# A change to a kernel

A Trainium2 kernel in raw Bass. Each change is traced through the code before it is run; then its result is given, and at the end why.

## The inputs

The reference program's inputs, by name, type and shape:

~~~text
L0_attn_x: float32 [2, 2048, 256]
L0_attn_Wq: float32 [256, 256]
L0_attn_Wk: float32 [256, 256]
L0_attn_Wv: float32 [256, 256]
L0_attn_Wo: float32 [256, 256]
L0_ffn_rhs: float32 [256, 256]
~~~

## The kernel

This version passes the check below. Parts that the changes do not touch are left out, as marked.

~~~python
from contextlib import ExitStack
import concourse.bass as bass
from concourse import mybir
ALU = mybir.AluOpType
ACT = mybir.ActivationFunctionType
AX = mybir.AxisListType
F32 = mybir.dt.float32
BF16 = mybir.dt.bfloat16
P = 128
HEADS = 16
LN_EPS = 1e-5
INT8_MAX = 127.0
TINY = 1e-12
NEG = -1.0e30
ROUND = 1.5 * 2.0 ** 23
HG = 4
CH = 512
TPC = CH // P
# ... lines 19 to 22 left out
MAX_SLOTS = 2
PAIR = 2
def at_least(eng, sem, value):
    if not isinstance(value, int) or value > 0:
        eng.wait_ge(sem, value)
# ... lines 28 to 34 left out
def build(nc, x, wq, wk, wv, wo, ffn, out):
    B, T, D = x.shape
    DH = D // HEADS
    SCALE = float(DH) ** -0.5
    GROUPS = B * HEADS // HG
    CHUNKS = T // CH
    TILES = T // P
    HALVES = D // P
    GR = HG * DH
# ... lines 44 to 46 left out
    STEPS = [(c, kb) for c in range(CHUNKS) for kb in range(TPC * (c + 1))]
    NS = len(STEPS)
    FIRST = [STEPS.index((c, 0)) for c in range(CHUNKS)]
    LAST = [FIRST[c] + TPC * (c + 1) - 1 for c in range(CHUNKS)]
    ITEMS = [(i, b, min(CH, P * (i + 1) - CH * b), h)
             for i in range(TILES) for b in range(i // TPC + 1) for h in range(HG // PAIR)]
    NI = len(ITEMS)
    ITEM_COLS = [PAIR * w for _, _, w, _ in ITEMS]
# ... lines 55 to 58 left out
    OWN = 8
    AHEAD = NI - OWN
    EARLY = [c for c in range(CHUNKS) if LAST_ITEM[c] < AHEAD]
    LATE = [c for c in range(CHUNKS) if LAST_ITEM[c] >= AHEAD]
    KIND = ["steady"] * (GROUPS - 2) + ["full", "last"]
    STREAM = dict(
        steady=[(0, n) for n in range(AHEAD, NI)] + [(1, n) for n in range(AHEAD)],
        full=[(0, n) for n in range(AHEAD, NI)] + [(1, n) for n in range(NI)],
        last=[])
    ENDS = B * CHUNKS
    HALF = CH // 2
# ... lines 70 to 85 stand in the diff
                    amax=at["norm"] + 2 * at["gap"], lscale=at["norm"] + 3 * at["gap"], qscale=at["norm"] + 4 * at["gap"],
                    round=at["norm"] + 5 * at["gap"], stats2_0=at["mean2"], stats2_1=at["mean2"] + at["gap"],
                    aggr2=at["mean2"] + 2 * at["gap"], norm2_0=at["norm2"], norm2_1=at["norm2"] + at["gap"])
    SOON_DUE = [dict(steps_of(mean=3, norm=8, mean2=25, norm2=29, gap=1), project0=0, project1=1, rstd1=7, to_int=14, turn=15,
                     product=17, residual2=18, rstd2=28, store=31),
                dict(steps_of(mean=14, norm=19, mean2=31, norm2=35, gap=1), project0=2, project1=3, rstd1=18, to_int=25, turn=26,
# ... lines 92 to 105 stand in the diff
    QW = P // QUADS
    LAG = 2
    LOAD, READ, READ_FROM = 256, 2.5, 340
    PE_END = dict(project0=2048, project1=2048, product=1024, turn=800)
    DVE_END = dict(residual=1650, stats1_0=1000, stats1_1=1000, aggr1=850, norm1_0=1060, norm1_1=1060, amax=1630, lscale=850,
                   qscale=1700, round=1060, stats2_0=1000, stats2_1=1000, aggr2=850, norm2_0=1060, norm2_1=1060)
    def quota(stream, g):
        made = lambda m: PAIR * (max(ITEM_COLS[m] // PAIR, LOAD) + (LOAD if ITEMS[m][1] == ITEMS[m][0] // TPC else 0))
        read = lambda m: READ_FROM + READ * ITEM_COLS[m]
        work = lambda k, parts: sum(cost * len(soon_due(NS * g + k, part)) for part, cost in parts.items())
        def place(pace, early):
            at, done, free, seen, n, out = 0, 0, [0] * MAX_SLOTS, 0, 0, []
            for k, (c, kb) in enumerate(STEPS):
                out.append([])
                for j in range(HG):
                    at += max(CH - skip(c, kb), LOAD)
                    if n < len(stream) and free[n % MAX_SLOTS] <= at + early and seen * pace <= at:
                        at = max(at, free[n % MAX_SLOTS]) + made(stream[n][1])
                        done = max(done, at) + read(stream[n][1])
# ... lines 125 to 129 left out
                done = max(done, at if work(k, DVE_END) else 0) + work(k, DVE_END)
# ... lines 131 to 135 left out
        place = STREAM[KIND[g]].index((on, LAST_ITEM[c]))
        return min(NS - 1, min(k for k in range(NS) if QUOTA[g][k][-1] > place) + 1)
    TURNS = [[(turn_after(g, 0, c), 0, c) for c in LATE] + [(turn_after(g, 1, c), 1, c) for c in EARLY]
             for g in range(GROUPS - 1)] + [[(1 + n, 0, c) for n, c in enumerate(LATE)]]
    for turns in TURNS:
        assert all(k + 3 < FIRST[c] for k, on, c in turns if not on) and turns == sorted(turns, key=lambda t: t[0])
    STACKS_AT = [0, 1, 8, 16]
# ... lines 143 to 156 stand in the diff
    BANKS = 3
    def bank_order():
        order = [("first",)]
        for g in range(GROUPS):
            for k in range(NS):
                order += [("score", g, k, j) for j in range(HG)]
                for part in ("product", "turn", "project0", "project1"):
# ... lines 164 to 166 left out
    USE = bank_order()
    score_use = lambda g, k, j: USE["score", g, k, j]
    maxima_use = lambda g, c: USE.get(("maxima", g, c), 0)
    bank_of = lambda use: use % BANKS
# ... lines 171 to 179 left out
    with ExitStack() as ctx:
        sb = lambda name, shape, dt: ctx.enter_context(nc.sbuf_tensor(name, shape, dt))
        sem = lambda name: ctx.enter_context(nc.semaphore(name))
        ps_max = ctx.enter_context(nc.psum_tensor("ps_max", [P, PAIR * MAX_SLOTS, CH], F32))
        ps_score = ctx.enter_context(nc.psum_tensor("ps_score", [P, BANKS, CH], F32))
        ps_acc = ctx.enter_context(nc.psum_tensor("ps_acc", [P, CH], F32))
        ident = sb("ident", [P, P], F32)
# ... lines 187 to 189 left out
        wT = sb("wT", [P, 4, HALVES, D], F32)
        ffn_q = sb("ffn_q", [P, HALVES, D], BF16)
# ... lines 192 to 206 left out
        accS = sb("accS", [P, 2, CH], F32)
        EYE = 2 * DH
        V_words = V[:, :, :, :].rearrange("p g t r -> p (g t r)")
        end_words = sb("end_slots", [P, 6 * TPC * D], F32)
        W = TPC * D
# ... lines 212 to 241 left out
        made = sem("constants_set")
        room = [(end_words[:, :], 6), (V_words, 6)]
        pieces_of_room = [(buf, n * W) for buf, size in room for n in range(size)]
        slot = lambda m, n, shape, dt, off=0: words(pieces_of_room[SLOT[m] * 3 + n][0],
                                                    pieces_of_room[SLOT[m] * 3 + n][1] + off, shape, dt)
        o_in = lambda m: slot(m, 0, (HALVES, CH), F32)
        inv_in = lambda m: slot(m, 1, (HALVES, CH), F32)
        work = lambda m: slot(m, 2, (TPC, D), F32)
        hid = lambda m: slot(m, 1, (TPC, D), F32)
        hq = lambda m: slot(m, 0, (TPC, D), BF16)
# ... lines 252 to 266 stand in the diff
        stats = sb("stats", [P, SLOTS, 2, TPC, 6], F32)
        moments = sb("moments", [P, SLOTS, 2, TPC, 2], F32)
        var_eps = sb("var_eps", [P, SLOTS, 2, TPC], F32)
        rstd = sb("rstd", [P, SLOTS, 2, TPC], F32)
        minus_half = sb("minus_half", [P, TPH], F32)
        amax3 = sb("amax3", [P, SLOTS, TPC], F32)
        lscale = sb("lscale", [P, SLOTS, TPC], F32)
        linv = sb("linv", [P, SLOTS, TPC], F32)
        slot_sems = lambda name: [sem(f"{name}{n}") for n in range(SLOTS)]
        e_sums, e_back = slot_sems("sums_in"), slot_sems("inverses_out")
        e_in, e_x, e_out = slot_sems("outputs_in"), slot_sems("tokens_in"), slot_sems("results_out")
        e_rec = sem("sums_inverted")
        e_on = sem("outputs_normalised")
        e_y = sem("projected")
        e_res = sem("residual_added")
# ... lines 282 to 286 left out
        e_hq = sem("integers")
        e_turn = sem("integers_turned")
        e_take = sem("turned_copied")
        e_prod = sem("product_in_psum")
        e_scaled = sem("product_scaled")
        e_res2 = sem("second_residual")
        e_half = sem("half_set")
# ... lines 294 to 299 stand in the diff
        s_set = sem("ones_set")
        s_vg = sem("values_in")
        s_low = sem("block_maxima_set")
        s_piece = sem("max_buffer_written")
        s_reduced = sem("max_buffer_read")
        s_comb = sem("head_maxima")
        s_st = sem("score_bank_written")
        s_exp = sem("score_bank_read")
        s_pv = sem("steps_done")
        s_accS = sem("acc_copied")
        s_masked = sem("diagonals_masked")
        s_ost = [sem(f"heads_stored{n}") for n in range(2)]
        s_ms = sem("max_split")
        SL = 16 * len(Q_TERMS)
        OST = 16 * (HG + 1)
        SPLIT = 4
# ... lines 316 to 321 left out
        with nc.Block() as block:
            @block.sync
            def _(sp):
                def load_stack(q, p, c, stack, src, terms, done):
                    for t, a in enumerate(terms):
                        sp.dma_start(stack[DH * t:DH * t + DH, p, c, :, :],
                                     src[a, bass.ds((2 * q + p) * GR, GR), c * CH:c * CH + CH]
                                     .rearrange("(j d) n -> d j n", d=DH)).then_inc(done, 16)
# ... lines 330 to 332 left out
                def load_max_rows(g, p, c):
                    sp.wait_ge(s_ms, splits(g, c))
# ... lines 335 to 337 left out
                def store_heads(g, c):
                    sp.wait_ge(s_accS, CHUNKS * g + c + 1)
                    for j in range(HG):
                        sp.dma_start(heads_out[bass.ds(g * GR + j * DH, DH), c * CH:c * CH + CH],
                                     accS[EYE * j:EYE * j + DH, c % 2, :]).then_inc(s_ost[c % 2], 16)
                    sp.dma_start(row_sums[c, bass.ds(g * HG, HG), :],
                                 accS[DH:P:EYE, c % 2, :]).then_inc(s_ost[c % 2], 16)
                def group(g):
                    q, p = divmod(g, 2)
                    nq, np_ = divmod(g + 1, 2)
                    if g:
                        sp.wait_ge(s_st, score_use(g, 0, 0))
                    for k in range(NS):
                        for at, on, c in TURNS[g]:
# ... lines 352 to 358 stand in the diff
                        if k in STACKS_AT and 0 < g < GROUPS - 1:
                            load_stacks(nq, np_, STACKS_AT.index(k))
                        end_parts(NS * g + k)
                def end_parts(k):
                    for m in chunks_due(k, "sums_in"):
                        sums_in(m)
                    for m in chunks_due(k, "sums_back"):
                        sums_back(m)
                    for m in chunks_due(k, "load"):
                        load(m)
                    for e in due(k, "store"):
                        store_result(e)
# ... lines 371 to 375 left out
                def store_parts(n):
                    b, c = divmod(n, CHUNKS)
                    for u in range(QK_UNITS):
                        sp.wait_ge(part3, QK_UNITS * n + u + 1)
# ... lines 380 to 382 left out
                for n, w in enumerate((wq, wk, wv, wo, ffn)):
                    sp.dma_start(w_nat[:, n], w.rearrange("(h p) m -> p h m", p=P)).then_inc(w_in[n], 16)
# ... lines 385 to 387 left out
                for n in range(XCHUNKS):
# ... lines 389 to 394 left out
                    if n < CHUNKS:
                        sp.wait_ge(stored[n % 2], 16 * QK_UNITS * (n // 2 + 1))
# ... lines 397 to 399 left out
                sp.wait_ge(e_wo_set, 2)
                for j in range(HG):
                    r = P - GR + j * DH
                    sp.dma_start(wo_last[EYE * j:EYE * j + DH, :], wT[r:r + DH, 3, HALVES - 1, :]).then_inc(e_wo, 16)
                for n in range(2):
                    sp.wait_ge(stored[n], 16 * QK_UNITS * XCHUNKS // 2)
                place = lambda m: (m // CHUNKS, m % CHUNKS * CH)
# ... lines 407 to 413 stand in the diff
                        r, n = b * HEADS + h * (HEADS // HALVES), half_rows(m, h)
                        sp.dma_start(inv_in(m)[0:n, h, :], row_inv[m % CHUNKS, r:r + n // DH, :].unsqueeze(1)
                                     .broadcast_to([n // DH, DH, CH])).then_inc(e_in[SLOT[m]], 16)
                        sp.dma_start(o_in(m)[0:n, h, :], heads_out[r * DH:r * DH + n, t0:t0 + CH])\
                            .then_inc(e_in[SLOT[m]], 16)
                    sp.dma_start(work(m), x[b, t0:t0 + CH, :].rearrange("(t p) d -> p t d", p=P))\
                        .then_inc(e_x[SLOT[m]], 16)
                def sums_of(rows, m):
# ... lines 422 to 428 stand in the diff
                def sums_back(m):
                    sp.wait_ge(e_rec, 2 * (m + 1))
                    sp.dma_start(sums_of(row_inv, m), sums[0:sum_rows(m), SLOT[m], :]).then_inc(e_back[SLOT[m]], 16)
                def store_result(e):
                    m, s = divmod(e, 2)
                    b, t0 = place(m)
                    sp.wait_ge(e_norm[1], TPH * (e + 1))
                    sp.dma_start(out[b, t0 + s * HALF:t0 + s * HALF + HALF, :].rearrange("(t p) d -> p t d", p=P),
                                 half_of(work(m), s)).then_inc(e_out[SLOT[m]], 16)
                for g in range(GROUPS):
                    group(g)
# ... lines 440 to 446 stand in the diff
            def _(pe):
                def turn_x(n, h):
                    if h == 0:
                        pe.wait_ge(x_in[n % 2], 16 * (n // 2 + 1))
                        at_least(pe, x_copied_1, n)
                    else:
                        pe.wait_ge(x_copied_0, n + 1)
# ... lines 454 to 506 left out
                def front():
# ... lines 508 to 513 left out
                    done = 0
                    for n in range(XCHUNKS):
                        for u in range(UNITS_X):
# ... lines 517 to 531 left out
                            done = FRONT_QUOTA[n][u]
                        if n == FRONT_TURN:
                            turn_first_maxima()
                def product(bank, w, stack, moving, quads=True, stop=True):
# ... lines 536 to 559 left out
                def turn_maxima(g, c):
                    pe.wait_ge(s_comb, event(g, c) + 1)
                    use = maxima_use(g, c)
# ... lines 563 to 565 left out
                def values(g, k):
                    c, kb = STEPS[k]
                    s = skip(c, kb)
                    pe.wait_ge(s_exp, score_use(g, k, HG - 1) + 1)
# ... lines 570 to 573 left out
                    if kb == TPC * c:
                        pe.wait_ge(s_vg, CHUNKS * g + c + 1)
# ... lines 576 to 579 left out
                def group(g):
# ... lines 581 to 583 left out
                    for k, (c, kb) in enumerate(STEPS):
# ... lines 585 to 589 left out
                        for j in range(HG):
                            use = score_use(g, k, j)
                            at_least(pe, s_exp, use - BANKS + 1)
                            product(ps_score[:, bank_of(use), :], CH - s, KS[:, p, kb // TPC, j, kb % TPC * P:kb % TPC * P + P],
                                    QS[0:KROWS, p, c, j, s:CH]).then_inc(s_st, 1)
# ... lines 595 to 608 left out
                                turn_maxima(g + on, tc)
                def soon_parts(k):
                    for e in soon_due(k, "product"):
                        m, s = divmod(e, 2)
                        use = USE["product", e]
                        pe.wait_ge(s_exp, max(USE["turn", e] + 1, use - BANKS + 1))
                        for t in range(TPH):
                            at = s * HALF + t * P
                            for h in range(HALVES):
                                y = tiled(ps_score[:, bank_of(use), t * D:t * D + D], hqT(m)[:, h, at:at + P], ffn_q[:, h, :],
                                          h)
                        y.then_inc(s_st, 1)
                    for e in soon_due(k, "turn"):
                        m, s = divmod(e, 2)
                        use = USE["turn", e]
                        pe.wait_ge(e_hq, e + 1)
                        pe.wait_ge(s_exp, use - BANKS + 1)
                        for t in range(TPH):
                            for h in range(HALVES):
                                y = pe.transpose(ps_score[:, bank_of(use), :].bitcast(BF16)
                                                 [:, h * HALF + t * P:h * HALF + t * P + P],
                                                 half_of(hq(m), s)[:, t, h * P:h * P + P], ident_b[:, :])
                        y.then_inc(s_st, 1)
                    for t in range(TPH):
                        for e in soon_due(k, f"project{t}"):
                            m, s = divmod(e, 2)
                            use, at = USE[f"project{t}", e], s * HALF + t * P
                            pe.wait_ge(e_on, HALVES * (m + 1))
                            pe.wait_ge(s_exp, use - BANKS + 1)
                            for h in range(HALVES):
                                y = tiled(ps_score[:, bank_of(use), 0:D], o_in(m)[:, h, at:at + P], wT[:, 3, h, :], h)
                            y.then_inc(s_st, 1)
                def tiled(out, stack, moving, h):
                    for r in range(0, P, QW):
                        y = pe.matmul(out[r:r + QW], stack[:, r:r + QW], moving, start=h == 0, stop=h == HALVES - 1)
                    return y
                def end_parts(k):
                    for e in late_due(k, "product"):
                        m, s = divmod(e, 2)
                        pe.wait_ge(e_take, late(e) + 1)
                        at_least(pe, e_scaled, TPH * late(e))
                        for t in range(TPH):
                            for h in range(HALVES):
                                at = s * HALF + t * P
                                y = tiled(ps_max[:, 3, t * D:t * D + D], hqT(m)[:, h, at:at + P], ffn_q[:, h, :], h)
                        y.then_inc(e_prod, 1)
                    for e in late_due(k, "turn"):
                        m, s = divmod(e, 2)
                        pe.wait_ge(e_hq, e + 1)
                        at_least(pe, e_take, late(e))
                        for t in range(TPH):
                            for h in range(HALVES):
# ... lines 661 to 719 stand in the diff
                    act.wait_ge(x_turned, 2 * n + h + 1)
                    if h == 0:
                        at_least(act, v_proj, 2 * (n - 1))
                    act.copy(xT[:, n % 2, h, :], ps_acc[:, :]).then_inc((x_copied_0, x_copied_1)[h], 1)
                def first_part(n, u):
                    q = QK_UNITS * n + u
                    act.wait_ge(proj, q + 1)
                    if u == 0:
                        at_least(act, stored[n % 2], 16 * QK_UNITS * (n // 2))
                    act.copy(parts[:, n % 2, u, 0, :], ps_score[:, u % 3, :]).then_inc(part1, 1)
# ... lines 730 to 740 left out
                def take_first_maxima():
                    act.wait_ge(s_st, 1)
                    act.mul(neg_max[:, 0:len(EARLY), :],
                            ps_score[0:NM, 0, 0:len(EARLY) * P].rearrange("p (c n) -> p c n", n=P), -1.0).then_inc(s_exp, 1)
# ... lines 745 to 755 left out
                                copy_x(n + 1, u // 2)
                        if n == FRONT_TURN:
                            take_first_maxima()
                def take_maxima(g, c):
                    use = maxima_use(g, c)
                    act.wait_ge(s_st, use + 1)
                    at_least(act, s_ms, splits(g - 1, c))
# ... lines 763 to 769 stand in the diff
                        w = CH - skip(c, kb)
                        for j in range(HG):
                            use = score_use(g, k, j)
                            act.wait_ge(s_st, use + 1)
                            if j == 0:
                                at_least(act, s_pv, NS * g + k - 3)
                            act.activation(PR[:, k % 4, j, 0:w], ps_score[:, bank_of(use), 0:w], ACT.Exp,
                                           scale=SCALE).then_inc(s_exp, 1)
# ... lines 778 to 784 left out
                def soon_parts(k):
                    for e in soon_due(k, "product"):
                        m, s = divmod(e, 2)
                        use = USE["product", e]
                        act.wait_ge(s_st, use + 1)
                        for t in range(TPH):
                            at = s * TPH + t
                            y = act.activation(work(m)[:, at, :], ps_score[:, bank_of(use), t * D:t * D + D], ACT.Identity,
                                               scale=lscale[:, SLOT[m], at:at + 1])
                        y.then_inc(s_exp, 1)
                    for e in soon_due(k, "turn"):
                        m, s = divmod(e, 2)
                        use = USE["turn", e]
                        act.wait_ge(s_st, use + 1)
# ... lines 799 to 801 left out
                    for t in range(TPH):
                        for e in soon_due(k, f"project{t}"):
                            m, s = divmod(e, 2)
                            use = USE[f"project{t}", e]
                            act.wait_ge(s_st, use + 1)
                            act.copy(half_of(hid(m), s)[:, t, :], ps_score[:, bank_of(use), 0:D]).then_inc(s_exp, 1)
                def end_parts(k):
                    for e in late_due(k, "take"):
                        m, s = divmod(e, 2)
                        act.wait_ge(e_turn, late(e) + 1)
                        act.copy(hqT(m)[:, :, s * HALF:s * HALF + HALF],
                                 ps_max[:, 2, :].bitcast(BF16)[:, 0:HALVES * HALF].rearrange("p (h n) -> p h n", h=HALVES))\
                            .then_inc(e_take, 1)
                    for e in due(k, "to_int"):
                        m, s = divmod(e, 2)
                        act.wait_ge(e_q, QSTEPS * (e + 1))
                        if e < SOON_HALVES:
                            act.wait_ge(s_st, USE["project1", 2 * m + 1] + 1)
                        else:
                            act.wait_ge(e_y, TPH * late(2 * m + 2))
                        act.activation(half_of(hq(m), s), half_of(work(m), s), ACT.Copy, bias=-ROUND).then_inc(e_hq, 1)
# ... lines 823 to 830 left out
            def _(dve):
# ... lines 832 to 834 left out
                def item(g, n, before=0):
                    i, b, w, h = ITEMS[n]
                    use, slot_at = item_use(g, n), n % MAX_SLOTS * PAIR
# ... lines 838 to 882 left out
                def front():
# ... lines 884 to 887 left out
                    done = 0
                    for n in range(XCHUNKS):
                        for u in range(UNITS_X):
                            for m in range(done, FRONT_QUOTA[n][u]):
                                item(0, m)
                            done = FRONT_QUOTA[n][u]
# ... lines 894 to 909 left out
                def invert_sums(m):
                    z = SLOT[m]
                    dve.wait_ge(e_sums[z], 16 * (nth(m)))
                    rows = sums[0:sum_rows(m), z, :]
                    dve.tensor_scalar(rows, rows, TINY, None, ALU.max).then_inc(e_rec, 1)
                    dve.wait_ge(e_rec, 2 * m + 1)
                    dve.reciprocal(rows, rows).then_inc(e_rec, 1)
# ... lines 917 to 924 left out
                def stats_of(src, e, which, t):
                    at = e % 2 * TPH + t
                    dve.bn_stats(stats[:, SLOT[e // 2], which, at, :], src[:, at, :]).then_inc(e_stat[which], 1)
                def moments_of(e, which):
                    z = SLOT[e // 2]
                    dve.wait_ge(e_stat[which], TPH * (e + 1))
                    for t in range(e % 2 * TPH, e % 2 * TPH + TPH):
                        dve.bn_aggr(moments[:, z, which, t, :], stats[:, z, which, t, :]).then_inc(e_mom[which], 1)
                def norm(dst, src, e, which, t):
                    z, at = SLOT[e // 2], e % 2 * TPH + t
                    dve.wait_ge(e_rstd[which], 2 * (e + 1))
                    dve.tensor_scalar(dst[:, at, :], src[:, at, :], moments[:, z, which, at, 0:1], rstd[:, z, which, at:at + 1],
                                      ALU.subtract, ALU.mult).then_inc(e_norm[which], 1)
                rows_of = lambda e: slice(e % 2 * TPH, e % 2 * TPH + TPH)
                def largest(e):
                    m, s = divmod(e, 2)
                    dve.wait_ge(e_norm[0], TPH * (e + 1))
                    dve.tensor_reduce(amax3[:, SLOT[m], rows_of(e)], half_of(hid(m), s), AX.X, ALU.max,
                                      apply_absolute_value=True).then_inc(e_q, 1)
                def scales(e):
                    z, rows = SLOT[e // 2], rows_of(e)
# ... lines 946 to 949 left out
                    dve.reciprocal(linv[:, z, rows], lscale[:, z, rows]).then_inc(e_q, 1)
                def scaled(e):
                    m = e // 2
                    dve.wait_ge(e_q, QSTEPS * e + 3)
                    for t in range(e % 2 * TPH, e % 2 * TPH + TPH):
                        dve.tensor_scalar(work(m)[:, t, :], hid(m)[:, t, :], linv[:, SLOT[m], t:t + 1], INT8_MAX,
                                          ALU.mult, ALU.min).then_inc(e_q, 1)
                def rounded(e):
                    m, s = divmod(e, 2)
# ... lines 959 to 978 stand in the diff
                    for t in range(TPH):
                        for e in due(k, f"stats2_{t}"):
                            dve.wait_ge(e_res2, e + 1)
                            stats_of(hid(e // 2), e, 1, t)
                    for e in due(k, "aggr2"):
                        moments_of(e, 1)
                    for e in late_due(k, "scale"):
                        m, s = divmod(e, 2)
                        dve.wait_ge(e_prod, late(e) + 1)
                        for t in range(TPH):
                            at = s * TPH + t
                            dve.scalar_tensor_tensor(out=work(m)[:, at, :], in0=ps_max[:, 3, t * D:t * D + D],
                                                     scalar=lscale[:, SLOT[m], at:at + 1], in1=ffn_scale[:, :],
                                                     op0=ALU.mult, op1=ALU.mult).then_inc(e_scaled, 1)
# ... lines 993 to 1003 left out
                    for e in due(k, "residual"):
                        m, s = divmod(e, 2)
                        if s == 0:
                            dve.wait_ge(e_x[SLOT[m]], 16 * nth(m))
                        if e < SOON_HALVES:
                            dve.wait_ge(s_exp, USE["project1", e] + 1)
                            y = half_of(hid(m), s)
                        else:
                            dve.wait_ge(e_y, TPH * (late(e) + 1))
                            y = ps_max[:, s, :].rearrange("p (t d) -> p t d", d=D)
                        dve.tensor_tensor(half_of(work(m), s), y, half_of(work(m), s), ALU.add).then_inc(e_res, 1)
                    for t in range(TPH):
                        for e in due(k, f"stats1_{t}"):
                            dve.wait_ge(e_res, e + 1)
# ... lines 1018 to 1023 stand in the diff
                    end_parts(k)
            @block.gpsimd
            def _(pool):
                def constants():
                    pool.memset(ident[:, :], 0.0).then_inc(made, 1)
                    pool.memset(ones[:, :], 1.0).then_inc(made, 1)
                    pool.memset(mask_q[:, :], 0.0).then_inc(made, 1)
                    pool.wait_ge(made, 3)
                    pool.affine_select(out=ident[:, :], in_=ident[:, :], compare_op=ALU.not_equal, fill=1.0,
                                       base=0, pattern=[[-1, P]], channel_multiplier=1).then_inc(made, 1)
                    pool.wait_ge(made, 4)
                    pool.tensor_copy(ident_b[:, :], ident[:, :]).then_inc(ready, 1)
# ... lines 1036 to 1042 left out
                def values_in(g, r):
                    pool.tensor_copy(VG[:, TPC * r:TPC * r + TPC, :, 0:DH],
                                     V[:, bass.ds(g, 1), TPC * r:TPC * r + TPC, :]
                                     .rearrange("p g t (j d) -> p (g t) j d", d=DH)).then_inc(s_vg, 1)
                def mask(g, k):
                    pool.wait_ge(s_exp, score_use(g, k, HG - 1) + 1)
                    block = PR[:, k % 4, :, 0:P]
                    pool.affine_select(out=block, in_=block, compare_op=ALU.is_ge, fill=0.0, base=0,
                                       pattern=[[0, HG], [1, P]], channel_multiplier=-1).then_inc(s_masked, 1)
                def split_maxima(g, c, use, n=1):
                    done = splits(g, c) - SPLIT
                    at_least(pool, s_mrow[c], 16 * PARTS * g)
                    pool.wait_ge(s_exp, use + 1)
                    pool.tensor_copy(max_parts[:, c:c + n, 0, :], neg_max[:, c:c + n, :]).then_inc(s_ms, 1)
                    pool.wait_ge(s_ms, done + 1)
                    pool.tensor_tensor(max_rest[:, c:c + n, :], neg_max[:, c:c + n, :], max_parts[:, c:c + n, 0, :],
                                       ALU.subtract).then_inc(s_ms, 1)
                    pool.wait_ge(s_ms, done + 2)
                    pool.tensor_copy(max_parts[:, c:c + n, 1, :], max_rest[:, c:c + n, :]).then_inc(s_ms, 1)
                    pool.wait_ge(s_ms, done + 3)
# ... lines 1063 to 1079 left out
                def rstds(e, which):
                    z, rows = SLOT[e // 2], slice(e % 2 * TPH, e % 2 * TPH + TPH)
# ... lines 1082 to 1087 left out
                def end_parts(k):
                    for e in due(k, "rstd2"):
                        rstds(e, 1)
                    for e in due(k, "residual2"):
                        m, s = divmod(e, 2)
                        if e < SOON_HALVES:
                            pool.wait_ge(s_exp, USE["product", e] + 1)
                            for t in range(s * TPH, s * TPH + TPH):
                                pool.tensor_tensor(work(m)[:, t, :], work(m)[:, t, :], ffn_scale[:, :], ALU.mult)\
                                    .then_inc(e_wide, 1)
                            pool.wait_ge(e_wide, TPH * (e + 1))
                        else:
                            pool.wait_ge(e_scaled, TPH * (late(e) + 1))
                        pool.tensor_tensor(half_of(hid(m), s), half_of(work(m), s), half_of(hid(m), s), ALU.add)\
                            .then_inc(e_res2, 1)
                    for e in due(k, "rstd1"):
                        rstds(e, 0)
                    for m in chunks_due(k, "outputs"):
                        z = SLOT[m]
                        pool.wait_ge(e_in[z], 2 * 16 * HALVES * (nth(m)))
                        for h in range(HALVES):
                            rows = o_in(m)[0:half_rows(m, h), h, :]
                            pool.tensor_tensor(rows, rows, inv_in(m)[0:half_rows(m, h), h, :], ALU.mult).then_inc(e_on, 1)
# ... lines 1111 to 1151 left out
~~~

## The check

Each version is built for the chip and then run in the instruction-level simulator with its race detector on. The run must end, and the outputs must be finite and agree with the reference within bounds. A version can fail by a data race, a semaphore race, a deadlock, NaN or inf, wrong values, a read of memory that it has not written, or a refusal by the build. The simulator fills memory that was never written with NaN and refuses most reads of bytes that still belong to an earlier tile. The race detector takes semaphore waits and drains, with what follows from them, as order. Queue order serves between TensorE's matmuls and transposes, except in the row-tile case below; on another engine it does not order a compute instruction's write after an earlier compute instruction's read, whatever the distance. It also counts as data races, when nothing orders them, two engines on one PSUM bank and 32-partition quadrant, reads included; two matmuls from different row tiles of one tiling mode into one bank and quadrant; and two Pool instructions in which different Q7 cores both read or both write the same 16 partitions, the cores being counted from each operand's start partition. A wait on an engine's compute instruction covers its earlier compute instructions. Most reads of SBUF or PSUM bytes last written under another tensor's name are refused, padding included.

## Change 1, to the kernel above

~~~diff
--- before.py
+++ after.py
@@ -70,16 +70,19 @@
     TPH = HALF // P
     SOON = 3
     SOON_HALVES = 2 * SOON
-    SLOT = [0, 1, 0, 1, 2, 3, 0, 2]
+    SLOT = [0, 1, 0, 1, 2, 3, 0, 1]
     SLOTS = 4
     ALL = GROUPS * NS
     LAST_GROUP = (GROUPS - 1) * NS
     SOON_START = [NS * (GROUPS // B - 1 + m) + 26 for m in range(SOON)]
-    CHUNK_START = SOON_START + [LAST_GROUP + k for k in (2, 15, 24, 35, 38)]
-    HALF_START = [at for at in SOON_START for s in range(2)] + \
-        [LAST_GROUP + k for k in (2, 5, 15, 17, 24, 26, 35, 37)] + [ALL + 1, ALL + 2]
-    SOON_CHUNK_DUE = dict(sums_in=-17, sums_back=-14, load=-7, outputs=-2)
-    CHUNK_DUE = dict(sums_in=-9, sums_back=-7, load=-6, outputs=-2)
+    JOINED = range(CHUNKS, ENDS)
+    COPIED = [LAST_GROUP + FIRST[c] + 1 for c in range(1, CHUNKS)] + [ALL - 1]
+    HALF_START = [at for at in SOON_START for s in range(2)] + [LAST_GROUP, LAST_GROUP + 2] + \
+        [at for k in COPIED[:-1] for at in (k + 2, k + 4)] + [ALL + 1, ALL + 2]
+    soon_chunk = lambda at: dict(sums_in=at - 17, sums_back=at - 14, load=at - 7, outputs=at - 2)
+    CHUNK_DUE = [soon_chunk(at) for at in SOON_START] + [
+        {part: LAST_GROUP + k for part, k in zip(("sums_in", "sums_back", "load", "outputs"), at)}
+        for at in ((-16, -13, -11, -4), (-14, -11, -6, 1), (-13, -9, 2, 8), (-8, -4, 6, 14), (5, 9, 21, 29))]
     def steps_of(**at):
         return dict(residual=at["mean"], stats1_0=at["mean"] + at["gap"], stats1_1=at["mean"] + 2 * at["gap"],
                     aggr1=at["mean"] + 3 * at["gap"], norm1_0=at["norm"], norm1_1=at["norm"] + at["gap"],
@@ -92,14 +95,15 @@
                      product=28, residual2=29, rstd2=34, store=37)]
     LATE_DUE = dict(steps_of(mean=2, norm=4, mean2=11, norm2=13, gap=0), project0=0, project1=1, rstd1=3, to_int=6, turn=7,
                     take=7, product=8, scale=9, residual2=10, rstd2=12, store=14)
-    LAST_DUE = dict(steps_of(mean=1, norm=3, mean2=10, norm2=12, gap=0), rstd1=2, to_int=5, turn=6, take=6, product=7, scale=8,
-                    residual2=9, rstd2=11, store=13)
-    DUE = [SOON_DUE[e % 2] if e < SOON_HALVES else LATE_DUE if e < 2 * ENDS - 2 else LAST_DUE for e in range(2 * ENDS)]
+    JOIN_DUE = dict(LATE_DUE, project0=-2, project1=-2, spread=0, normalise=0, finish=1)
+    DUE = [SOON_DUE[e % 2] if e < SOON_HALVES else JOIN_DUE if e // 2 in JOINED else LATE_DUE for e in range(2 * ENDS)]
     DONE_AT = max(HALF_START[e] + max(DUE[e].values()) for e in range(2 * ENDS))
     def due(k, part):
         return [e for e in range(2 * ENDS) if part in DUE[e] and HALF_START[e] + DUE[e][part] == k]
     def chunks_due(k, part):
-        return [m for m in range(ENDS) if CHUNK_START[m] + (SOON_CHUNK_DUE if m < SOON else CHUNK_DUE)[part] == k]
+        return [m for m in range(ENDS) if CHUNK_DUE[m][part] == k]
+    def joins_due(k):
+        return [m for m in JOINED if HALF_START[2 * m] - 1 == k]
     soon_due = lambda k, part: [e for e in due(k, part) if e < SOON_HALVES]
     late_due = lambda k, part: [e for e in due(k, part) if e >= SOON_HALVES]
     QUADS = 4
@@ -143,14 +147,17 @@
     XCHUNKS = B * CHUNKS
     UNITS_X, QK_UNITS = 6, 4
     FRONT_TURN = XCHUNKS - 2
+    STACK_LAG = 2
     FRONT_QUOTA, n, seen = [], 0, 0
     for m in range(XCHUNKS):
         FRONT_QUOTA.append([])
         for u in range(UNITS_X):
+            made = 0
             share = max(0, UNITS_X * m + u + 1 - MIX_FROM) / (UNITS_X * XCHUNKS - MIX_FROM)
-            while n < AHEAD and seen < sum(ITEM_COLS[:AHEAD]) * share:
+            while n < AHEAD and seen < sum(ITEM_COLS[:AHEAD]) * share and made < 3 \
+                    and ITEMS[n][0] // TPC + STACK_LAG <= m:
                 seen += ITEM_COLS[n]
-                n += 1
+                n, made = n + 1, made + 1
             FRONT_QUOTA[m].append(n)
     assert FRONT_QUOTA[-1][-1] == AHEAD
     RESTS = 3
@@ -252,15 +259,17 @@
         hqT = lambda m: slot(m, 0, (HALVES, CH), BF16, W // 2)
         spread = sb("spread", [P, P], F32)
         wo_last = sb("wo_last", [P, D], F32)
-        inv_last = sb("inv_last", [P, CH], F32)
+        last_sums = sb("last_sums", [P, TPC, HG], F32)
         e_wo = sem("wo_last_in")
         e_wo_set = sem("last_constants")
-        e_spread = sem("sums_spread")
+        e_token = sem("sums_by_token")
+        e_spread = sem("inverses_spread")
         e_last = sem("last_outputs_normalised")
+        groups_under = lambda m: -(-(SLOT[m] - 1) * 3 * W // (TILES * GR))
         nth = lambda m: SLOT[:m + 1].count(SLOT[m])
         half_of = lambda tiles, s: tiles[:, s * TPH:s * TPH + TPH, :]
         NSUM = HEADS * CH // P
-        heads_in = lambda m: HEADS - HG * (m == ENDS - 1)
+        heads_in = lambda m: HEADS - HG * (m in JOINED)
         sum_rows = lambda m: heads_in(m) * CH // NSUM
         half_rows = lambda m, h: min(P, heads_in(m) * DH - h * P)
         sums = sb("sums", [P, SLOTS, NSUM], F32)
@@ -294,6 +303,10 @@
         e_wide = sem("product_times_weights_scale")
         QSTEPS = 3 + TPH + 1
         late = lambda e: e - SOON_HALVES
+        LAST_STEPS = 4
+        joined = lambda m: m - JOINED[0]
+        token_bank = ps_max[:, 2, HALF:HALF + TPC * HG]
+        spread_bank = lambda m, s: ps_score[:, s, 0:HALF] if m == ENDS - 1 else ps_max[:, 2, HALF:CH]
         s_qs = [[sem(f"q_stack{p}_in{c}") for c in range(CHUNKS)] for p in range(2)]
         s_ks = [[sem(f"k_stack{p}_in{c}") for c in range(CHUNKS)] for p in range(2)]
         s_mrow = [sem(f"max_rows_in{c}") for c in range(CHUNKS)]
@@ -352,7 +365,7 @@
                             if k == min(at + 2, NS - 1):
                                 load_max_rows(g + on, np_ if on else p, c)
                         for c in range(1, CHUNKS):
-                            if k == FIRST[c] + 2:
+                            if k == FIRST[c] + 2 and g < GROUPS - 1:
                                 store_heads(g, c - 1)
                         if k == 1 and g:
                             store_heads(g - 1, CHUNKS - 1)
@@ -407,7 +420,7 @@
                 def load(m):
                     b, t0 = place(m)
                     if SLOT[m] >= 2:
-                        sp.wait_ge(s_vg, CHUNKS * GROUPS)
+                        sp.wait_ge(s_vg, CHUNKS * groups_under(m))
                     at_least(sp, e_out[SLOT[m]], 2 * 16 * (nth(m) - 1))
                     sp.wait_ge(e_back[SLOT[m]], 16 * nth(m))
                     for h in range(HALVES):
@@ -422,7 +435,7 @@
                     b, c = divmod(m, CHUNKS)
                     return rows[c, b * HEADS:b * HEADS + heads_in(m), :].rearrange("h (a n) -> (h a) n", n=NSUM)
                 def sums_in(m):
-                    done = GROUPS // B * (m // CHUNKS + 1) - (m == ENDS - 1)
+                    done = GROUPS // B * (m // CHUNKS + 1) - (m in JOINED)
                     sp.wait_ge(s_ost[m % CHUNKS % 2], OST * (CHUNKS // 2 * (done - 1) + m % CHUNKS // 2 + 1))
                     at_least(sp, e_back[SLOT[m]], 16 * (nth(m) - 1))
                     sp.dma_start(sums[0:sum_rows(m), SLOT[m], :], sums_of(row_sums, m)).then_inc(e_sums[SLOT[m]], 16)
@@ -440,7 +453,7 @@
                 for k in range(ALL, DONE_AT + 1):
                     end_parts(k)
                 for n in range(2):
-                    sp.wait_ge(s_ost[n], OST * (CHUNKS * GROUPS // 2 - n))
+                    sp.wait_ge(s_ost[n], OST * CHUNKS * (GROUPS - 1) // 2)
                 for n in range(SLOTS):
                     sp.wait_ge(e_out[n], 2 * 16 * SLOT.count(n))
             @block.tensor
@@ -661,59 +674,70 @@
                                 y = pe.transpose(ps_max[:, 2, :].bitcast(BF16)[:, h * HALF + t * P:h * HALF + t * P + P],
                                                  half_of(hq(m), s)[:, t, h * P:h * P + P], ident_b[:, :])
                         y.then_inc(e_turn, 1)
+                    for m in joins_due(k):
+                        token_sums(m)
+                    for e in due(k, "spread"):
+                        spread_inverses(e)
+                    for e in due(k, "finish"):
+                        finish_projection(e)
                 def project(k, t):
                     for e in late_due(k, f"project{t}"):
                         m, s = divmod(e, 2)
-                        if m == ENDS - 1:
-                            continue
                         if t == 0:
                             pe.wait_ge(e_on, HALVES * (m + 1))
                             pe.wait_ge(s_reduced, NI * GROUPS)
                             pe.wait_ge(e_res, e - 1)
+                        at = s * HALF + t * P
+                        if m in JOINED:
+                            for h in range(HALVES):
+                                n = half_rows(m, h)
+                                pe.matmul(ps_max[:, s, t * D:t * D + D], o_in(m)[0:n, h, at:at + P], wT[0:n, 3, h, :],
+                                          start=t == 0 and h == 0, stop=False)
+                            continue
                         for h in range(HALVES):
-                            at = s * HALF + t * P
                             y = tiled(ps_max[:, s, t * D:t * D + D], o_in(m)[:, h, at:at + P], wT[:, 3, h, :], h)
                         y.then_inc(e_y, 1)
-                def project_last():
-                    m = ENDS - 1
-                    pe.wait_ge(e_on, HALVES * (m + 1))
-                    pe.wait_ge(e_res, 2 * m)
-                    for s in range(2):
-                        for t in range(TPH):
-                            for h in range(HALVES):
-                                at, n = s * HALF + t * P, half_rows(m, h)
-                                pe.matmul(ps_max[:, s, t * D:t * D + D], o_in(m)[0:n, h, at:at + P],
-                                          wT[0:n, 3, h, :], start=t == 0 and h == 0, stop=False)
-                def spread_sums():
-                    pe.wait_ge(e_wo_set, 3)
-                    pe.wait_ge(s_accS, CHUNKS * GROUPS)
-                    for s in range(2):
-                        pe.matmul(ps_score[:, s, 0:HALF], spread[:, :], accS[:, (CHUNKS - 1) % 2, s * HALF:s * HALF + HALF],
-                                  start=True, stop=True).then_inc(e_spread, 1)
-                def finish_projection(s):
-                    pe.wait_ge(e_last, 3 * (s + 1))
-                    if s == 0:
+                def token_sums(m):
+                    if m == JOINED[0]:
+                        pe.wait_ge(e_wo_set, 3)
+                    at_least(pe, e_last, LAST_STEPS * joined(m))
+                    pe.wait_ge(s_accS, CHUNKS * (GROUPS - 1) + m % CHUNKS + 1)
+                    for t in range(TPC):
+                        y = pe.matmul(token_bank[:, t * HG:t * HG + HG], accS[:, m % 2, t * P:t * P + P], spread[:, 0:P:EYE],
+                                      start=True, stop=True)
+                    y.then_inc(e_token, 1)
+                def spread_inverses(e):
+                    m, s = divmod(e, 2)
+                    pe.wait_ge(e_last, LAST_STEPS * joined(m) + 2 + (s if m < ENDS - 1 else 0))
+                    for t in range(TPH):
+                        for j in range(HG):
+                            y = pe.matmul(spread_bank(m, s)[j * EYE:j * EYE + EYE, t * P:t * P + P],
+                                          last_sums[:, s * TPH + t, j:j + 1].broadcast_to([P, EYE]), ident[:, :],
+                                          start=True, stop=True)
+                    y.then_inc(e_spread, 1)
+                def finish_projection(e):
+                    m, s = divmod(e, 2)
+                    pe.wait_ge(e_last, LAST_STEPS * joined(m) + 3 + s)
+                    if e == 2 * JOINED[0]:
                         pe.wait_ge(e_wo, 16 * HG)
                     for t in range(TPH):
                         at = s * HALF + t * P
-                        pe.matmul(ps_max[:, s, t * D:t * D + D], accS[:, (CHUNKS - 1) % 2, at:at + P],
+                        pe.matmul(ps_max[:, s, t * D:t * D + D], accS[:, m % 2, at:at + P],
                                   wo_last[:, :], start=False, stop=t == TPH - 1).then_inc(e_y, 1)
                 front()
-                pe.wait_ge(s_set, 1 + 2 * CHUNKS)
+                pe.wait_ge(s_set, 1 + CHUNKS)
                 pe.wait_ge(rest1, QK_UNITS * XCHUNKS)
                 pe.wait_ge(v_copied, 2 * XCHUNKS)
                 for g in range(GROUPS):
+                    if g == 1:
+                        pe.wait_ge(s_set, 1 + 2 * CHUNKS)
                     group(g)
-                project_last()
                 for k in range(NS - LAG, NS):
                     values(GROUPS - 1, k)
-                spread_sums()
                 for k in range(ALL, DONE_AT + 1):
-                    end_parts(k)
-                    if 0 <= k - ALL - 1 < 2:
-                        finish_projection(k - ALL - 1)
                     for t in range(TPH):
                         project(k, t)
+                    end_parts(k)
             @block.scalar
             def _(act):
                 def copy_x(n, h):
@@ -763,7 +787,10 @@
                     act.mul(neg_max[:, c, :], ps_score[0:NM, bank_of(use), 0:P], -1.0).then_inc(s_exp, 1)
                 def copy_acc(g, c):
                     act.wait_ge(s_pv, NS * g + LAST[c] + 1)
-                    at_least(act, s_ost[c % 2], OST * (CHUNKS // 2 * g + c // 2))
+                    if g < GROUPS - 1 or c < 2:
+                        at_least(act, s_ost[c % 2], OST * (CHUNKS // 2 * g + c // 2))
+                    else:
+                        act.wait_ge(e_y, TPH * late(2 * (JOINED[c - 2] + 1)))
                     act.copy(accS[:, c % 2, :], ps_acc[:, :]).then_inc(s_accS, 1)
                 def group(g):
                     for k, (c, kb) in enumerate(STEPS):
@@ -959,20 +986,23 @@
                     dve.wait_ge(e_q, QSTEPS * e + 3 + TPH)
                     dve.tensor_scalar(half_of(work(m), s), half_of(work(m), s), -INT8_MAX, ROUND, ALU.max, ALU.add)\
                         .then_inc(e_q, 1)
-                def normalise_last(s):
+                def invert_last(m):
+                    dve.wait_ge(e_token, joined(m) + 1)
+                    rows = last_sums[:, :, :].rearrange("p t j -> p (t j)")
+                    dve.tensor_scalar(rows, token_bank, TINY, None, ALU.max).then_inc(e_last, 1)
+                    dve.wait_ge(e_last, LAST_STEPS * joined(m) + 1)
+                    dve.reciprocal(rows, rows).then_inc(e_last, 1)
+                def normalise_last(e):
+                    m, s = divmod(e, 2)
                     cols = slice(s * HALF, s * HALF + HALF)
-                    dve.wait_ge(e_spread, s + 1)
-                    dve.tensor_scalar(inv_last[:, cols], ps_score[:, s, 0:HALF], TINY, None, ALU.max).then_inc(e_last, 1)
-                    dve.wait_ge(e_last, 3 * s + 1)
-                    dve.reciprocal(inv_last[:, cols], inv_last[:, cols]).then_inc(e_last, 1)
-                    dve.wait_ge(e_last, 3 * s + 2)
-                    dve.tensor_tensor(accS[:, (CHUNKS - 1) % 2, cols], accS[:, (CHUNKS - 1) % 2, cols], inv_last[:, cols],
-                                      ALU.mult).then_inc(e_last, 1)
+                    dve.wait_ge(e_spread, 2 * joined(m) + s + 1)
+                    dve.tensor_tensor(accS[:, m % 2, cols], accS[:, m % 2, cols], spread_bank(m, s), ALU.mult)\
+                        .then_inc(e_last, 1)
                 def end_parts(k):
-                    for m in chunks_due(k, "sums_back"):
-                        invert_sums(m)
-                    if 0 <= k - ALL < 2:
-                        normalise_last(k - ALL)
+                    for e in due(k, "normalise"):
+                        normalise_last(e)
+                    for m in joins_due(k):
+                        invert_last(m)
                     for t in range(TPH):
                         for e in due(k, f"norm2_{t}"):
                             norm(work(e // 2), hid(e // 2), e, 1, t)
@@ -1018,6 +1048,8 @@
                             stats_of(work(e // 2), e, 0, t)
                     for e in due(k, "aggr1"):
                         moments_of(e, 0)
+                    for m in chunks_due(k, "sums_back"):
+                        invert_sums(m)
                 for g in range(GROUPS):
                     group(g)
                 for k in range(ALL, DONE_AT + 1):
~~~

### Trace

1. The hunks, in order:
- Constants: `SLOT[7]` becomes 1; `HALF_START` and `CHUNK_DUE` are re-timed; `JOINED` and `COPIED` are new.
- `JOIN_DUE` replaces `LAST_DUE`, with parts spread, normalise and finish; `joins_due` is new.
- `FRONT_QUOTA`: at most three items per unit, and a lag behind the chunks.
- Buffers: `inv_last` gives way to `last_sums`; `e_token` and `groups_under` are new; `heads_in` is 12 for every joined chunk.
- `token_bank` and `spread_bank` lie in PSUM `ps_max[:, 2]`, except that the last chunk's spread uses `ps_score`.
- SP: no stores of the last group's own heads; `load` waits for fewer groups; `sums_in` and the final `s_ost` wait change.
- PE: `token_sums`, `spread_inverses` and `finish_projection` in `end_parts`; `project` handles joined chunks; `s_set` is waited on in two stages.
- ACT: `copy_acc` waits on `e_y` for c of 2 or more in the last group.
- DVE: `invert_last` and `normalise_last` are split; `invert_sums` moves to the end of `end_parts`.

2. Constants. Eight `SLOT` entries make B * CHUNKS = 8, and the timings fit B = 2, CHUNKS = 4. Then D = 256, NS = 40, GROUPS = 8, LAST_GROUP = 280, ALL = 320, FIRST = [0, 4, 12, 24]. JOINED is 4..7 and COPIED is [285, 293, 305, 319]. `HALF_START` from e = 6 on reads 280, 282, 287, 289, 295, 297, 307, 309, 321, 322: sixteen entries in all. `joins_due` fires at 286, 294, 306 and 320.

3. Slot reuse. Chunk 7 now follows chunks 1 and 3 in slot 1. Does its load at 301 overwrite live bytes? `at_least(sp, e_out[SLOT[m]], 2 * 16 * (nth(m) - 1))` asks for 64, which means both halves of chunks 1 and 3. Chunk 3 is stored at 294 and 296, earlier on SP's queue, so the wait can be met and it protects the bytes. Chunk 6 follows chunk 2 in slot 0, stored well before 286.

4. `groups_under`. For slot 2, -(-1 * 3072 // 1024) = 3; for slot 3 it is 6. The V pieces hold 1024 words each, one group (16 tiles of 64). Slot 2 covers groups 0..2 and slot 3 groups 3..5. The waits `s_vg >= 12` and `>= 24` cover exactly those groups' `values_in` reads.

5. `sums_in`. For chunk 4, `done` = 7 and the wait is OST * 13 on `s_ost[0]`, the store of (6, 0). SP issues the store of (6, 2) on the same semaphore at step 266, before `sums_in(4)`. Could its increments satisfy the wait early? `copy_acc(6, 2)` has `at_least(act, s_ost[c % 2], OST * (CHUNKS // 2 * g + c // 2))`, again 13 * OST, and the store waits for that copy. Hence (6, 0) has landed first. Chunk 7 waits for OST * 14 on `s_ost[1]`; (6, 3) is issued at 281 and `sums_in(7)` is at 285. The final wait, OST * 14 on each, matches seven groups of two stores.

6. accS reuse in the last group. `copy_acc(7, 2)` waits for `e_y >= TPH * late(10)` = 8: four increments from chunk 3 and four from chunk 4's finish at 288 and 290. That finish waits on `e_last`, so DVE's normalisation writes are also covered. c = 3 waits for 12, reached at 298. Neither copy waits on anything later than itself.

7. New operands. `token_sums` takes the stationary `accS[:, m % 2, t*P:+P]` and moving `spread[:, 0:P:EYE]`, giving [128, 4] per tile. The removed matmul used all of `spread` as stationary, giving each head's sum on 32 rows, so one column in 32 yields one sum per head. The fill of `spread` is left out. `spread_inverses` writes 32 partitions at `j * EYE`, a column tile with K = 128. It reads `last_sums` after both steps of `invert_last` (e_last of at least 2), so that tensor is written before its first read.

8. Projection accumulation. For joined chunks the first matmul in bank s has `start=t == 0 and h == 0`, and later ones accumulate or overwrite where bits are clear. The PSUM page of the Trainium skill states that `first_mm` clears the whole bank in the written quadrants; one start per bank therefore suits two column ranges. `e_res >= e - 1` protects the same bank's earlier half: e = 8 at 285 asks for 7, reached by DVE at 282. No stall arises there.

9. Bank `ps_max[:, 2]` now has two uses. Turns write it as bf16: HALVES * HALF = 512 elements, fp32 columns 0..255, which ACT's `take` reads. Token sums and spread inverses use columns 256..511. The columns are disjoint, but all four quadrants of one 2 KiB bank are shared. The Trainium skill's PSUM page says any two different engines on one bank and quadrant collide, disjoint columns included. Are the engines kept apart in time?

10. Take k = 287. For e = 6, `HALF_START` is 280 and LATE_DUE has `turn=7`, `take=7`: both fall at 287. For e = 8, `HALF_START` is 287 and `spread=0`: also 287. In PE's `end_parts(287)` the turn loop runs first, ending with `y.then_inc(e_turn, 1)`. `joins_due(287)` is empty, and then `spread_inverses(8)` runs in the same call, so the unseen place where group calls `end_parts` does not matter.

11. The wait there is `pe.wait_ge(e_last, LAST_STEPS * joined(m) + 2 + ...)` = 2 for e = 8. Those two increments come from `invert_last(4)` on DVE at 286, which depends on `e_token`, raised by PE at 286, before the turn. Neither can depend on ACT's `take(6)`, which itself waits for `e_turn >= 1` from 287. Right after the turn, PE may therefore write columns 256..511 of bank 2 while `act.copy(hqT(m)..., ps_max[:, 2, :]...)` reads columns 0..255 over all 128 partitions.

12. Does another line close this? The turn's own `at_least(pe, e_take, late(e))` is 0 for e = 6 and is placed before the turn. The next `e_take` wait on PE is `product` for e = 6 at 288, after the spread. `take(6)` waits only for `e_turn`. Program order on PE puts the spread after the turn, but gives nothing against ACT. The pair is unordered on every schedule.

13. The same shape repeats. At 287 DVE's `normalise_last(8)` reads bank 2 after `e_spread`, also unordered with `take(6)`. At 289 turn(7) and spread(9) meet. At 294 turn(8) is followed by `token_sums(5)`, which waits for `e_last >= 4` and `s_accS`, not for `take(8)`.

14. Conversely, do later turns write while DVE reads the bank? Turn(7) at 289 waits for `e_take >= 1`; normalise(8) has been waited for by `finish` at 288 through `e_last >= 3`. That direction is closed here.

15. Remaining places. The last chunk's spread uses `ps_score` banks 0 and 1, behind `e_last` and, through `s_accS >= 32`, ACT's earlier reads. Its projections run at 319 and 320, before finish at 322 and 323. AHEAD = 72, and the front's last 24 items (tiles 12..14) become legal from m = 5 on, with room for 54; MIX_FROM is unseen. No cyclic wait was found.

16. Weighing: slots, store counts and accumulator reuse hold. The shared bank 2 lacks an order between ACT's take and PE's spread, at 287 first, on every schedule. The forecast is a data race reported as a PSUM bank conflict.

Verdict before the run: it fails with a data race (chance of passing: 4 in 100).

### Result

The version failed with a data race.

~~~text
PsumBankConflict: PSUM bank conflict (core 0): PE WRITE(ps_max) and the earlier DVE READ(ps_max) both use PSUM bank 2, partitions 0-31, and nothing orders them: the earlier instruction is DVE instruction #872 and engine PE is only synchronized with DVE instructions through #867.
Prior Instruction I-22795 : DVE TensorScalarPtr wait:S[sums_by_token]>=1 out=[dt.float32@last_sums_set:[[16, 128], [1, 16]]] in=[dt.float32@ps_max_set+1280:[[2048, 128], [1, 16]], 0.000000000001] op0=AluOpType.max reverse0=False op1=AluOpType.bypass reverse1=False apply_transpose=False is_tensor_scalar_addr=False is_scalar_tensor_tensor=False is_tensor_tensor_scan=False negate_second_output=False  update:S[last_outputs_normalised]++1
Current Instruction I-16399 :  PE Matmult wait:S[integers]>=7 out=[dt.bfloat16@ps_max_set+2048:[[4096, 128], [1, 128]]] in=[dt.bfloat16@ident_b_set:[[128, 128], [1, 128]], dt.bfloat16@end_slots_set+6144:[[12288, 128], [1, 128]]] start_tensor_calc=True stop_tensor_calc=True is_transpose=True tile_size=(128, 128) tile_position=(0, 0) 
~~~

## Trying a fix

PE's transpose, waiting for `integers` >= 7, is the turn of e = 6 at step 287. The DVE read is the `tensor_scalar` of `invert_last(4)`, issued at 286, whose input at byte 1280 is `token_bank`. The turn waits only for `e_hq` and zero of `e_take`; the wait on `e_last` comes after it, in `spread_inverses(8)`. PE has seen DVE through #867, not #872. The new `token_bank` and `spread_bank` lines made bank 2 shared. At 296 turn(9) likewise precedes the wait for `normalise_last(10)`. In the other direction, spread(8), spread(9) and `token_sums(5)` follow turns without awaiting ACT's take. With bank 2 still shared, repair must order both directions, and can do so at PE, the bank's only writer: turns behind all earlier DVE reads, join writes behind all earlier takes.

~~~diff
--- before.py
+++ after.py
@@ -306,4 +306,7 @@
         LAST_STEPS = 4
         joined = lambda m: m - JOINED[0]
+        turned = lambda k: sum(HALF_START[e] + DUE[e]["turn"] <= k for e in range(SOON_HALVES, 2 * ENDS))
+        joins_read = lambda k: sum(2 for m in JOINED if HALF_START[2 * m] - 1 < k) + \
+            sum(1 for e in range(2 * JOINED[0], 2 * ENDS) if HALF_START[e] < k)
         token_bank = ps_max[:, 2, HALF:HALF + TPC * HG]
         spread_bank = lambda m, s: ps_score[:, s, 0:HALF] if m == ENDS - 1 else ps_max[:, 2, HALF:CH]
@@ -670,4 +673,5 @@
                         pe.wait_ge(e_hq, e + 1)
                         at_least(pe, e_take, late(e))
+                        at_least(pe, e_last, joins_read(k))
                         for t in range(TPH):
                             for h in range(HALVES):
@@ -676,6 +680,8 @@
                         y.then_inc(e_turn, 1)
                     for m in joins_due(k):
+                        at_least(pe, e_take, turned(k))
                         token_sums(m)
                     for e in due(k, "spread"):
+                        at_least(pe, e_take, turned(k))
                         spread_inverses(e)
                     for e in due(k, "finish"):
~~~

The turns at 287 and 296 now wait for `e_last` of 2 and 7, and the join writes at 287, 289 and 294 for `e_take` of 1, 2 and 3. Every DVE and ACT read of bank 2 is then ordered through PE. The new risk is a deadlock: three waits need ACT's take of the same step, which follows that step's exponentials, so PE's unseen `end_parts` call must come after its scores, as is likely. An unrelated hidden fault also remains possible. Chance of passing: 80 in 100.

The patched version passed the check.

The pass confirms the forecast: no race or deadlock showed, though the patched version was not run on a chip. The patch cures the fault and keeps the layout, giving up overlap of joins with takes. It orders slightly more than needed: `joins_read` counts the reciprocals, and spreads 14 and 15 use `ps_score`. No run tested the added waits singly. "input at byte 1280" is wrong: 1280 counts float32 elements. The places of PE's and ACT's `end_parts` calls are in left-out lines and were guessed.

## Why change 1 failed

The rule comes from the check and the PSUM page of the Trainium skill: two engines on one bank and quadrant at the same time collide, even in disjoint columns, and the check counts the pair wherever nothing orders it. By that page a chip raises an error and readers mostly get wrong data, so an overlap would do harm.

Before the change bank 2 carried only turns and takes in these steps, and `at_least(pe, e_take, late(e))` kept each turn behind the earlier take.

The trace in hindsight. The forecast of a data race reported as a PSUM bank conflict was right. Steps 9 to 12 decided it: they found bank 2 shared and its users unordered, but followed take(6) against spread(8), not the reported pair.

Step 14 is false: "That direction is closed here." It holds for turn(7) against normalise(8), but turn(6) and turn(9) had no such cover; the failing run stopped before turn(9).

Step 16 names only the lack "between ACT's take and PE's spread, at 287 first"; the code does leave that pair unordered, but the reported pair comes before it, since PE issues turn(6) before that spread.

The patched version keeps sums and spreads in bank 2 and closes the conflicts of steps 11 to 13 with waits on `e_take`. Its pass bears out the slot and store counts, which it leaves as they were. Steps 7 and 15 rested partly on left-out lines.

To carry over. When a new result is put into unused columns of a PSUM bank, list every engine's reads and writes of that bank and quadrant, and check each PE write against earlier DVE and ACT reads as well as the reverse, and DVE's accesses against ACT's, reads included.
